# A change to a kernel

A Trainium2 kernel in Tile. Each change is traced through the code before it is run; then its result is given, and at the end why.

## The inputs

The reference program's inputs, by name, type and shape:

~~~text
x: float32 [12500, 256]
src: int32 [200000]
dst: int32 [200000]
L0_gnn_W_pre: float32 [256, 256]
L0_gnn_b_pre: float32 [256]
L0_gnn_W1: float32 [256, 256]
L0_gnn_b1: float32 [256]
L0_gnn_W2: float32 [256, 256]
L0_gnn_b2: float32 [256]
L0_gnn_W_post: float32 [256, 256]
L0_gnn_b_post: float32 [256]
L1_gnn_weight: float32 [256, 256]
L1_gnn_attn_l: float32 [4, 64]
L1_gnn_attn_r: float32 [4, 64]
~~~

## The kernel

This version passes the check below. Parts that the changes do not touch are left out, as marked.

~~~python
from contextlib import ExitStack
import concourse.bass as bass
import concourse.tile as tile
from concourse import mybir
from concourse._compat import with_exitstack
from concourse.masks import make_identity
F32 = mybir.dt.float32
BF16 = mybir.dt.bfloat16
I32 = mybir.dt.int32
AF = mybir.ActivationFunctionType
ALU = mybir.AluOpType
AX = mybir.AxisListType
PSUM = bass.MemoryType.PSUM
DRAM = bass.MemoryType.DRAM
P = 128
# ... lines 16 to 36 left out
):
    nc = tc.nc
    N, D = x.shape
    (E,) = src.shape
    H, C = attn_l.shape
    KC = D // P
    WT = 2
    WN = WT * P
    NW = -(-N // WN)
    NT = NW * WT
    ET = -(-E // P)
    EG = -(-ET // P)
    U = -(-E // (NW * P)) + 2
    assert EG * P >= ET + U and N <= E and D == H * C
    DA = D + 2 * H
    const = ctx.enter_context(tc.tile_pool(name="const", bufs=1))
    work = ctx.enter_context(tc.tile_pool(name="work", bufs=2))
    psum = ctx.enter_context(tc.tile_pool(name="psum", bufs=2, space=PSUM))
    dram = ctx.enter_context(tc.tile_pool(name="dram", bufs=1, space=DRAM))
# ... lines 56 to 61 left out
    nc.gpsimd.iota(iota_n, pattern=[[1, WN]], base=0, channel_multiplier=0,
                   allow_small_or_imprecise_dtypes=True)
    eps = const.tile([P, 1], F32, name="eps")
    nc.vector.memset(eps, EPS)
    src_t = const.tile([P, EG * P], I32, name="src_t")
# ... lines 67 to 71 left out
    rows = const.tile([P, NT, D], F32, name="rows")
# ... lines 73 to 80 left out
    with tc.tile_pool(name="prep", bufs=1) as prep:
        full = E // (P * P)
        whole, rest = divmod(E - full * P * P, P)
        def load_edges(e, pad, name):
# ... lines 85 to 89 left out
            at = full * P * P
# ... lines 91 to 124 left out
        lo = prep.tile([P, EG, NW], F32, name="lo")
        nc.gpsimd.iota(lo, pattern=[[0, EG], [WN, NW]], base=0, channel_multiplier=0,
                       allow_small_or_imprecise_dtypes=True)
        number = prep.tile([P, EG, NW], F32, name="number")
        nc.gpsimd.iota(number, pattern=[[P, EG], [0, NW]], base=0, channel_multiplier=1,
                       allow_small_or_imprecise_dtypes=True)
# ... lines 131 to 136 left out
        ends = prep.tile([P, EG, NW], F32, name="ends")
        nc.vector.scalar_tensor_tensor(ends, number, 1.0, may, op0=ALU.add, op1=ALU.mult)
# ... lines 139 to 154 left out
    with tc.tile_pool(name="deg", bufs=1) as deg:
# ... lines 156 to 168 left out
        B = 16
        for t0 in range(0, ET, B):
            n = min(B, ET - t0)
            hot_p = deg.tile([P, B, P], BF16, name="hot_p", bufs=2)
            hot_t = deg.tile([P, B, NT], BF16, name="hot_t", bufs=2)
# ... lines 174 to 181 left out
        nc.scalar.activation(root, count, AF.Sqrt, bias=1.0)
# ... lines 183 to 229 left out
    def add_edges(table):
        with tc.tile_pool(name="edges", bufs=2) as ep:
            for w in range(NW):
                why = "made on the chip from tile numbers, which are in these bounds"
                first = nc.values_load(bounds[0:1, 0, w:w + 1], min_val=0, max_val=ET - 1,
                                       skip_runtime_bounds_check_because=why)
                end = nc.values_load(bounds[0:1, 1, w:w + 1], min_val=0, max_val=ET,
                                     skip_runtime_bounds_check_because=why)
                with tc.For_i(first, end, U) as t:
# ... lines 239 to 244 left out
                    for j in range(U):
                        got = ep.tile([P, D], F32, name="got", bufs=16)
                        nc.gpsimd.indirect_dma_start(
                            out=got, out_offset=None, in_=table[:],
                            in_offset=bass.IndirectOffsetOnAxis(ap=frm[:, j:j + 1], axis=0))
                        hot = ep.tile([P, WN], F32, name="hot", bufs=4)
# ... lines 251 to 303 left out
        got = work.tile([P, WT, DA], F32, name="xa")
# ... lines 305 to 309 left out
    G = 7
    left = table3[:].rearrange("n (a h) -> (n a) h", h=H)
    with tc.tile_pool(name="att", bufs=2) as ap:
        for t0 in range(0, NT, G):
            g = min(G, NT - t0)
            xa = ap.tile([P, G, DA], F32, name="xg", bufs=3)
            al = ap.tile([P, G, H], F32, name="al", bufs=3)
            for j in range(g):
                nc.gpsimd.indirect_dma_start(
                    out=xa[:, j, :], out_offset=None, in_=table3[:],
                    in_offset=bass.IndirectOffsetOnAxis(ap=dst_i[:, t0 + j:t0 + j + 1], axis=0))
                nc.gpsimd.indirect_dma_start(
                    out=al[:, j, :], out_offset=None, in_=left,
                    in_offset=bass.IndirectOffsetOnAxis(ap=al_i[:, t0 + j:t0 + j + 1], axis=0))
# ... lines 324 to 336 left out
            res = ap.tile([P, G, D], F32, name="res", bufs=3)
            for j in range(g):
# ... lines 339 to 341 left out
                mix = ap.tile([P, C], F32, name="mix")
# ... lines 343 to 372 left out
):
    nc = tc.nc
    N, D = x.shape
    (E,) = src.shape
    H, C = attn_l.shape
    KC = D // P
    J = 14
    CE = J * P
    NCH = -(-E // CE)
    NT = -(-N // P)
    assert D == H * C
    M = 112
    LAG = 96
    OFF = 2 * LAG + P
# ... lines 387 to 390 left out
    DA = D + 2 * H
    DR = D + H
    G = 7
    NG = NT // G
    assert NG * G == NT
    nj = [min(J, -(-(E - c * CE) // P)) for c in range(NCH)]
    complete = [min(max((M * c - LAG) // P, 0), NT) for c in range(NCH)] + [NT]
    assert NCH <= P and complete[NCH - 1] >= NT - 2
    const = ctx.enter_context(tc.tile_pool(name="fconst", bufs=1))
    dram = ctx.enter_context(tc.tile_pool(name="fdram", bufs=1, space=DRAM))
    table1 = dram.tile([NT * P, D1], F32, name="ftable1")
    table2 = dram.tile([NT * P, D], F32, name="ftable2")
    kept_x = dram.tile([NT * P, D], F32, name="kept_x")
    AC = -(-N // CE)
# ... lines 405 to 413 stand in the diff
    iota_w = const.tile([P, P], F32, name="iota_w")
    nc.gpsimd.iota(iota_w, pattern=[[1, P]], base=0, channel_multiplier=0,
                   allow_small_or_imprecise_dtypes=True)
    eps = const.tile([P, 1], F32, name="feps")
    nc.vector.memset(eps, EPS)
    warm = const.tile([P, 1], F32, name="warm")
    nc.scalar.activation(warm, eps, AF.Sqrt)
    src_t = const.tile([P, NCH, J], I32, name="fsrc_t")
    to_t = const.tile([P, NCH, J], F32, name="to_t")
    offs = const.tile([1, NCH], I32, name="offs")
    dinv = const.tile([P, NT], F32, name="fdinv")
# ... lines 425 to 431 stand in the diff
    from_0 = const.tile([P, TW, J], F32, name="from_0")
    keeps = const.tile([NCH, 2], F32, name="keeps")
    counted = const.tile([1, 1], F32, name="fcounted")
    lane = const.tile([P, 1], F32, name="lane")
    nc.gpsimd.iota(lane, pattern=[[0, 1]], base=0, channel_multiplier=1,
                   allow_small_or_imprecise_dtypes=True)
    wf = const.tile([P, KC, D], F32, name="wf")
    bb = const.tile([2, D], F32, name="bb")
    with tc.tile_pool(name="fprep", bufs=1) as prep:
        LB = 16
        R = 2 * LB
        NL = 2 * LAG + P
        L = 7
        c_of = [0, 28, 56, 84, 105, NCH]
        NPT = len(c_of) - 1
        CP = [c_of[k + 1] - c_of[k] for k in range(NPT)]
        Q = [n // L for n in CP]
        I = J * max(Q)
        BLOCK = 4 * max(CP)
        JB = [min(BLOCK // n, J) for n in CP]
        NA = NT * P // LB
        AW = [(n * M + NL) // LB + 2 for n in CP]
        AW = [n + n % 2 for n in AW]
        assert all(n % L == 0 for n in CP) and M % LB == 0 and max(AW) <= 256
        a_of = [max(M * c - LAG, 0) // LB for c in c_of[:-1]]
        w_of = [0] + [((M * c - LAG) // P) // G * G for c in c_of[1:-1]] + [NT]
        last = E - (NCH - 1) * CE
        edges = ExitStack()
        rows_p = edges.enter_context(tc.tile_pool(name="frows", bufs=1))
        def load_edges(e, pad, name):
            t = rows_p.tile([NCH, CE], I32, name=name)
            if last < CE:
                nc.vector.memset(t[:, last:], pad)
            some = (NCH - 1) // 16 * 16
            for c0, c1 in ((0, some), (some, NCH - 1)):
                nc.sync.dma_start(t[c0:c1, :],
                                  e[c0 * CE:c1 * CE].rearrange("(c e) -> c e", e=CE))
# ... lines 469 to 502 left out
        nc.gpsimd.iota(iota_r, pattern=[[1, R], [0, BLOCK]], base=0, channel_multiplier=0,
                       allow_small_or_imprecise_dtypes=True)
# ... lines 505 to 512 left out
        nc.gpsimd.iota(iota_a, pattern=[[0, L], [1, max(AW)]], base=0, channel_multiplier=0,
                       allow_small_or_imprecise_dtypes=True)
        sel = prep.tile([2 * R, P // LB, P], F32, name="sel")
        nc.gpsimd.memset(sel, 0.0)
        for r0, base, keep in ((0, 0, [-1, LB - 1]), (R, LB, [1, -LB])):
# ... lines 518 to 527 left out
        near = rows_p.tile([NCH, CE], F32, name="near_f")
# ... lines 529 to 570 left out
        with tc.tile_pool(name="wpsum", bufs=2, space=PSUM) as psum:
# ... lines 572 to 589 left out
        with tc.tile_pool(name="fpsum", bufs=2, space=PSUM) as psum, \
                tc.tile_pool(name="cpsum", bufs=1, space=PSUM) as cpsum:
# ... lines 592 to 609 left out
            for k, q in enumerate(Q):
                nc.tensor.matmul(pa[:J * q, k, :], low_q[k].rearrange("c j q -> c (j q)"),
                                 by_kl[:, k, :], start=True, stop=True)
                nc.scalar.activation(a_bf[:J * q, k, :], pa[:J * q, k, :], AF.Copy,
                                     scale=1.0 / LB, bias=-float(a_of[k]))
# ... lines 615 to 627 left out
            def stats(g):
                w0 = g * G
# ... lines 630 to 638 left out
            def count_block(k, j0):
                m = min(JB[k], J - j0)
                n, q_n, rows = CP[k], Q[k], J * Q[k]
                hot = prep.tile([P, R * BLOCK], BF16, name="hot_r", bufs=2)
                hot = hot[:, :R * m * n].rearrange("p (r j c) -> p r j c", j=m, c=n)
                near = near_t[:, None, j0:j0 + m, c_of[k]:c_of[k + 1]]
# ... lines 645 to 648 left out
                    parts[k] = cpsum.tile([I, R, L], F32, name="tiles", bufs=2)[:rows]
# ... lines 650 to 655 left out
            def place(k):
                rows, aw = J * Q[k], AW[k]
                tiles = prep.tile([I, R, L], BF16, name="tiles_b", bufs=2)[:rows]
                nc.scalar.activation(tiles, parts[k], AF.Copy)
                hot = prep.tile([I, L * max(AW)], BF16, name="hot_n", bufs=2)
                hot = hot[:rows, :L * aw].rearrange("i (l a) -> i l a", a=aw)
# ... lines 662 to 670 left out
                w0, w1 = w_of[k], w_of[k + 1]
                nw = w1 - w0
# ... lines 673 to 688 left out
            def norms(k):
                w0, w1 = w_of[k], w_of[k + 1]
# ... lines 691 to 695 left out
            def scale(both):
# ... lines 697 to 704 left out
                for i in range(G):
# ... lines 706 to 711 left out
                    else:
                        nc.scalar.activation(h, h, AF.Relu, bias=nb[:, w:w + 1],
                                             scale=sc[:, w:w + 1])
# ... lines 715 to 718 left out
            n_stats, due, late = 1, [], None
# ... lines 720 to 724 left out
            for s, (k, j0) in enumerate(blocks):
# ... lines 726 to 732 left out
                if late is not None:
                    place(late)
                    late = None
                    due.append((s + 2, k - 1 if k and j0 == 0 else k))
                if j0 + JB[k] >= J:
                    late = k
# ... lines 739 to 748 left out
            place(late)
            due.append((len(blocks), late))
            while n_stats < NG or due:
                if to_scale and to_scale[0] + 1 < n_stats:
                    scale(False)
                one_more()
                if due:
                    norms(due.pop(0)[1])
            while to_scale:
                scale(True)
# ... lines 759 to 761 left out
        psum = wpsum.enter_context(tc.tile_pool(name="kpsum", bufs=1, space=PSUM))
# ... lines 763 to 765 left out
        some = prep.tile([P, 1], F32, name="degs")
        nc.vector.tensor_reduce(some, deg, AX.X, ALU.add)
        nc.tensor.transpose(pk[:, 1, :], some, ident)
        nc.vector.tensor_reduce(counted, pk[:, 1, :], AX.X, ALU.add)
        nc.vector.tensor_scalar(counted, counted, float(E + NT * P), None, op0=ALU.is_equal)
        wide = prep.tile([NCH, P], F32, name="wide")
        nc.vector.tensor_copy(wide, base.to_broadcast([NCH, P]))
# ... lines 773 to 779 stand in the diff
        nc.vector.tensor_copy(root_t, pr)
        nc.sync.dma_start(roots, root_t)
        wpsum.close()
    wb = const.tile([P, KC, D], F32, name="fwb")
    wo = const.tile([P, KC, D], F32, name="fwo")
    b2c = const.tile([P, KC], F32, name="fb2c")
    bob = const.tile([P, D], F32, name="fbob")
    wg = const.tile([P, KC, DA], F32, name="fwg")
    def check_chunks(work, psum):
        last = E - (NCH - 1) * CE
        far = work.tile([P, 2, NCH], F32, name="far2", bufs=1)
        nc.vector.tensor_reduce(far[:, 0, :], to_t, AX.X, ALU.min)
        c, (n, r) = NCH - 1, divmod(last, P)
        nc.vector.tensor_reduce(far[:, 1, :c], to_t[:, :c, :], AX.X, ALU.max)
        nc.vector.tensor_reduce(far[:, 1, c:], to_t[:, c, None, :n], AX.X, ALU.max)
        if r:
            nc.vector.tensor_tensor(far[:r, 1, c:], far[:r, 1, c:], to_t[:r, c, n:n + 1], ALU.max)
        pt = psum.tile([P, KC + 1, P], F32, name="fpt", bufs=1)
        for i in range(2):
            nc.tensor.transpose(pt[:NCH, i, :], far[:, i, :], ident)
        ends = work.tile([NCH, 2], F32, name="far_ends", bufs=1)
        nc.vector.tensor_reduce(ends[:, 0:1], pt[:NCH, 0, :], AX.X, ALU.min)
        nc.vector.tensor_reduce(ends[:, 1:2], pt[:NCH, 1, :], AX.X, ALU.max)
        nc.vector.tensor_scalar(ends[:, 0:1], ends[:, 0:1], 0.0, None, op0=ALU.is_ge)
        nc.vector.tensor_tensor(ends[:, 1:2], ends[:, 1:2], keeps[:, 1:2], ALU.is_lt)
        nc.vector.tensor_mul(ends[:, 0:1], ends[:, 0:1], ends[:, 1:2])
        nc.vector.tensor_mul(ends[:, 0:1], ends[:, 0:1], keeps[:, 0:1])
        nc.tensor.transpose(pt[:1, 2, :NCH], ends[:, 0:1], ident[:NCH, :NCH])
        kept = work.tile([1, 1], F32, name="n_kept", bufs=1)
        nc.vector.tensor_reduce(kept, pt[:1, 2, :NCH], AX.X, ALU.add)
        nc.vector.tensor_add(kept, kept, counted)
        nc.vector.tensor_scalar(bad_row, kept, -1.0, float(NCH + 1), op0=ALU.mult, op1=ALU.add)
    def first_chunk():
        n0 = (NT - TW) * P
        for i in range(TW):
            nc.vector.tensor_scalar(from_0[:, i, :], src_t[:, 0, :], float(n0 + i * P), None,
                                    op0=ALU.subtract)
        nc.vector.tensor_scalar(src_0, src_t[:, 0, :], n0 - 1, None, op0=ALU.min)
# ... lines 818 to 823 stand in the diff
        nc.scalar.dma_start(b2c, b2.rearrange("(k p) -> p k", p=P))
        nc.scalar.dma_start(bob, b_post.partition_broadcast(P))
        for i, a in enumerate((attn_r, attn_l)):
            ar = work.tile([P, D], F32, name="far", bufs=1)
            nc.scalar.dma_start(ar, a.rearrange("h c -> (h c)").partition_broadcast(P))
            for k in range(KC):
                prod = work.tile([P, H, C], F32, name="fprod", bufs=1)
                nc.vector.tensor_mul(prod.rearrange("p h c -> p (h c)"), wg[:, k, :D], ar)
                nc.vector.tensor_reduce(wg[:, k, D + i * H:D + (i + 1) * H], prod, AX.X,
                                        ALU.add)
    def convolve(ep, table, stride, width, ahead, with_sum, psum, prepare, finish, lacking=False):
        state = {"w": 0, "n": 0}
        due, taken = [], {}
        new_rows = [max(min(P, NT * P - P * w - BW), 0) for w in range(NT)]
        def at(t, step, fills=None, then=None):
            d = {"t": t, "n": state["n"], "step": step, "fills": fills, "then": then}
            state["n"] += 1
            due.append(d)
            return d
        def do(d):
            if d in due:
                due.remove(d)
                if d["fills"]:
                    if taken.get(d["fills"]) is not None:
                        do(taken[d["fills"]])
                    taken[d["fills"]] = d["then"]
                d["step"](d["t"])
        def run(now=None):
            while due:
                d = min(due, key=lambda d: (d["t"], d["n"]))
# ... lines 854 to 856 left out
        def new_buf():
            buf = work.tile([P, KC, LW_BUF], F32, name="buf", bufs=2)
            sbuf = work.tile([1, LW_BUF], F32, name="sbuf", bufs=2) if with_sum else None
# ... lines 860 to 866 left out
        def turn_sums(rows, i, v):
            for k in range(KC):
                nc.tensor.transpose(v["pt"][:, i * KC + k, :], rows[:, k * P:(k + 1) * P], ident)
            if with_sum:
                nc.tensor.transpose(v["ps"][:, i, :], rows[:, D:D + 1], ident)
        def new_turned(v):
            v["pt"] = psum.tile([P, 2 * KC, P], F32, name="fturn", bufs=1)
            if with_sum:
                v["ps"] = psum.tile([1, 2, P], F32, name="fsum", bufs=1)
        state["buf"], state["at"] = new_buf(), 0
        for n0 in range(0, BW, P):
            v, n = {}, min(P, BW - n0)
            new_turned(v)
            turn_sums(load_rows(n0, n), 0, v)
            nc.vector.tensor_copy(state["buf"][0][:, :, n0:n0 + n], v["pt"][:, :KC, :n])
            if with_sum:
                nc.vector.tensor_copy(state["buf"][1][:, n0:n0 + n], v["ps"][:, 0, :n])
        def ready(w):
            if w < NT:
# ... lines 886 to 897 stand in the diff
                                    to[:, :, None].to_broadcast([P, n, P]), ALU.is_equal)
        def hot_of(c):
            n = nj[c]
            h = ep.tile([P, J, P], F32, name="fhot", bufs=3)
            one_hots(h[:, :n, :], to_0 if lacking and c == 0 else to_t[:, c, :n])
            return h
        def late_sums():
# ... lines 905 to 907 left out
            assert stride == TW * P
            for i in range(TW):
                one_hots(froms[:, :, i * P:(i + 1) * P], from_0[:, i, :])
            px = psum.tile([P, KC, P], F32, name="fpt", bufs=1)
            for i in range(TW):
                for j in range(J):
                    nc.tensor.matmul(px[:, i, :], froms[:, j, i * P:(i + 1) * P], h[:, j, :],
                                     start=(j == 0), stop=(j == J - 1))
            many = work.tile([P, KC, P], F32, name="fz", bufs=2)
            nc.scalar.activation(many, px, AF.Copy)
            return many, [load_rows((NT - TW + i) * P, P) for i in range(TW)]
        def close(c, acc, t):
            sb = work.tile([P, width], F32, name="fsums", bufs=3)
            nc.scalar.activation(sb, acc, AF.Copy)
            v = {}
            near = c + 3 >= NCH
            def turn(_):
                new_turned(v)
                turn_sums(sb, 0, v)
                if complete[c + 1] > state["w"] and state["next"][1] is not None:
                    turn_sums(state["next"][1], 1, v)
            def add(now):
                buf, sbuf = state["buf"]
                off = nc.values_load(offs[0:1, c:c + 1], engines=(mybir.EngineType.DVE,),
                                     min_val=0, max_val=OFF,
                                     skip_runtime_bounds_check_because="clamped on the chip")
# ... lines 934 to 940 left out
            def shift(now):
# ... lines 942 to 945 left out
                pre, rows = state["next"]
                steps = finish(w, buf[:, :, a:a + P], sbuf[:, a:a + P] if with_sum else None, pre,
# ... lines 948 to 978 left out
        tiles = [(c, j) for c in range(NCH) for j in range(nj[c])]
        hots = {0: hot_of(0)}
        assert KC == TW
        for t, (c, j) in enumerate(tiles):
# ... lines 983 to 987 left out
            some = lacking and c == 0
            nc.gpsimd.indirect_dma_start(
                out=got, out_offset=None, in_=table[:(NT - TW) * P, :] if some else table[:],
                in_offset=bass.IndirectOffsetOnAxis(
                    ap=src_0[:, j:j + 1] if some else src_t[:, c, j:j + 1], axis=0))
            if j == 2 and some:
                late = late_sums()
            if j == (5 if some else 2) and c + 1 < NCH:
                hots[c + 1] = hot_of(c + 1)
            nc.tensor.matmul(acc, hots[c][:, j, :], got[:, :width], start=(j == 0),
                             stop=(j == nj[c] - 1 and not some))
            if some and j == nj[c] - 1:
                for i in range(TW):
                    nc.tensor.matmul(acc, late[0][:, i, :], late[1][i], start=False,
# ... lines 1002 to 1006 left out
    def in_psum(psum, w, name, shape, other, other_shape, bufs=1):
        if w + 1 < NT:
            return psum.tile(shape, F32, name=name, bufs=1)
        return psum.tile(other_shape, F32, name=other, bufs=bufs)
    def fills(w, name):
        return name if w + 1 < NT else name + "_last"
    def prepare1(work, w):
        fs = work.tile([2, P], F32, name="fins", bufs=4)
        nc.sync.dma_start(fs[1:2, :], root_t[w:w + 1, :])
        return fs
    def finish1(work, psum, w, buf, sbuf, fs):
        nc.vector.tensor_copy(fs[:1, :], sbuf[:, :P])
        v = {}
        def d():
            po = v["po"] = in_psum(psum, w, "fpo", [P, D], "facc", [P, D + 1], 3)[:, :D]
            for k in range(KC):
                nc.tensor.matmul(po, buf[:, k, :P], wf[:, k, :], start=(k == 0), stop=False)
            nc.tensor.matmul(po, fs, bb, start=False, stop=True)
        def e():
            o = work.tile([P, D], F32, name="fo", bufs=3)
            nc.scalar.activation(o, v["po"], AF.Relu, scale=dinv2[:, w:w + 1])
            nc.scalar.dma_start(table2[w * P:(w + 1) * P, :], o)
# ... lines 1029 to 1044 stand in the diff
        convolve(ep, table1, D1, D + 1, 4, True, psum, lambda w: prepare1(work, w),
                 lambda w, b, s, pre, _: finish1(work, psum, w, b, s, pre))
    def prepare2(work, w):
        n = min(P, N - w * P)
        rb = work.tile([P, P], F32, name="rb", bufs=3)
        nc.sync.dma_start(rb, roots[w:w + 1, :].rearrange("a p -> (a p)").partition_broadcast(P))
        xb = work.tile([P, D], F32, name="fxb", bufs=3)
# ... lines 1052 to 1055 left out
    def finish2(work, psum, w, buf, pre, bias):
        v = {"root": pre[0], "x": pre[1]}
        def d():
            pz = in_psum(psum, w, "fpz", [P, D], "facc", [P, D], 2)
# ... lines 1060 to 1064 left out
        def e():
            y = work.tile([P, KC, P], F32, name="fy", bufs=1)
            for m in range(KC):
                nc.vector.scalar_tensor_tensor(y[:, m, :], v["root"], b2c[:, m:m + 1],
                                               v["pz"][:, m, :], op0=ALU.mult, op1=ALU.add)
            v["z"] = work.tile([P, KC, P], F32, name="fz", bufs=2)
            nc.scalar.activation(v["z"], y, AF.Relu)
            nc.vector.tensor_add(v["x"], v["x"], bias)
        def f():
            po = v["po"] = in_psum(psum, w, "fpo", [P, D], "facc", [P, D], 2)
            for m in range(KC):
                nc.tensor.matmul(po, v["z"][:, m, :], wo[:, m, :], start=(m == 0),
                                 stop=(m == KC - 1))
        def g():
            x2 = v["x2"] = work.tile([P, D], F32, name="fx2", bufs=3)
            nc.vector.scalar_tensor_tensor(x2, v["po"], dinv[:, w:w + 1], v["x"],
                                           op0=ALU.mult, op1=ALU.add)
# ... lines 1082 to 1087 left out
            nc.scalar.activation(v["sc"], mv[:, 1:2], AF.Sqrt, bias=eps)
        def h():
            nc.vector.reciprocal(v["sc"], v["sc"])
            v["nb"] = work.tile([P, 1], F32, name="nb2")
            nc.vector.scalar_tensor_tensor(v["nb"], v["mv"][:, 0:1], -1.0, v["sc"],
                                           op0=ALU.mult, op1=ALU.mult)
            v["h"] = work.tile([P, D], F32, name="h2")
            nc.scalar.activation(v["h"], v["x2"], AF.Relu, bias=v["nb"], scale=v["sc"])
        def i():
            pt = v["pt2"] = in_psum(psum, w, "fpt", [P, KC, P], "fturn", [P, 2 * KC, P])
            for k in range(KC):
                nc.tensor.transpose(pt[:, k, :], v["h"][:, k * P:(k + 1) * P], ident)
        def k():
            v["ht"] = work.tile([P, KC, P], F32, name="ht2")
# ... lines 1102 to 1137 stand in the diff
        to_all = pool.tile([P, CE], I32, name="to_all", bufs=bufs)
        nc.sync.dma_start(to_all, dst[c * CE:(c + 1) * CE].partition_broadcast(P))
        return to_all
    def turn_hots(pool, c, to_all, bufs):
# ... lines 1142 to 1249 stand in the diff
                nc.sync.dma_start(out[n0:n0 + k * P, :].rearrange("(c p) d -> p c d", p=P),
                                  res[:, :k, :])
# ... lines 1252 to 1263 stand in the diff
        bad = flag.tile([1, 1], I32, name="bad")
        with ExitStack() as ctx:
            with tc.manual_schedule():
                fast_path(ctx, tc, bad, *args)
        n_bad = nc.values_load(bad[0:1, 0:1], min_val=0, max_val=1 << 20,
                               skip_runtime_bounds_check_because="a count of chunks")
        with tc.If(n_bad > 0):
            with ExitStack() as ctx:
                general_path(ctx, tc, *args)
_INS = ['x', 'src', 'dst', 'L0_gnn_W_pre', 'L0_gnn_b_pre', 'L0_gnn_W1', 'L0_gnn_b1', 'L0_gnn_W2',
# ... lines 1274 to 1276 left out
def kernel(**inputs):
# ... lines 1278 to 1282 left out
    for name in _INS:
        a = _np.ascontiguousarray(inputs[name])
        arrays[f"in_{name}_dram"] = a
        args.append(nc.dram_tensor(f"in_{name}_dram", a.shape, mybir.dt.from_np(a.dtype), kind="ExternalInput").ap())
    for i, (shape, dtype) in enumerate(_OUTS):
        dt = mybir.dt.from_np(_np.dtype(dtype))
        args.append(nc.dram_tensor(f"out_{i}_dram", shape, dt, kind="ExternalOutput").ap())
# ... lines 1290 to 1293 left out
~~~

## The check

Each version is built for the chip and then run in the instruction-level simulator with its race detector on. The run must end, and the outputs must be finite and agree with the reference within bounds. A version can fail by a data race, a semaphore race, a deadlock, NaN or inf, wrong values, a read of memory that it has not written, or a refusal by the build. The simulator fills memory that was never written with NaN and refuses most reads of bytes that still belong to an earlier tile. Tile gives a tile its slot at its first write; tiles of one tag take their slots in the order in which the code first writes them, while other ready work may be reordered; a deadlock over slots is found when the kernel is built. The race detector takes semaphore waits and drains, with what follows from them, as order. Queue order serves between TensorE's matmuls and transposes, except in the row-tile case below; on another engine it does not order a compute instruction's write after an earlier compute instruction's read, whatever the distance. It also counts as data races, when nothing orders them, two engines on one PSUM bank and 32-partition quadrant, reads included; two matmuls from different row tiles of one tiling mode into one bank and quadrant; and two Pool instructions in which different Q7 cores both read or both write the same 16 partitions, the cores being counted from each operand's start partition. A wait on an engine's compute instruction covers its earlier compute instructions. Most reads of SBUF or PSUM bytes last written under another tensor's name are refused, padding included.

## Change 1, to the kernel above

~~~diff
--- before.py
+++ after.py
@@ -405,9 +405,10 @@
     XW = (M * (AC - 1) + OFF + P - 1) // P + 1
     assert AC * J == NT and AC * CE <= E and XW < NT
     table_r = dram.tile([XW * P, DR], F32, name="table_r")
-    table_l = dram.tile([NT * P, H], F32, name="table_l")
-    LW = 3
-    table_e = dram.tile([NT * P, H], F32, name="table_e")
+    lo_rows = dram.tile([NT, P], BF16, name="lo_rows")
+    STAGES = [(0, 18), (18, 36), (36, 54), (54, 72), (72, 84)]
+    LATE = STAGES[-1][1]
+    NL_W = NT - LATE
     roots = dram.tile([NT, P], F32, name="roots")
     ident = const.tile([P, P], F32, name="fident")
     make_identity(nc, ident)
@@ -425,7 +426,8 @@
     dinv2 = const.tile([P, NT], F32, name="fdinv2")
     root_t = const.tile([NT, P], F32, name="root_t")
     base_b = const.tile([P, NCH], F32, name="base_b")
-    row_i = const.tile([P, AC], I32, name="row_i")
+    base_i = const.tile([1, AC], I32, name="base_i")
+    hi_t = const.tile([P, NT], F32, name="hi_t")
     TW = 2
     src_0 = const.tile([P, J], I32, name="src_0")
     to_0 = const.tile([P, J], F32, name="to_0")
@@ -773,7 +775,7 @@
         pb = psum.tile([P, NCH], F32, name="fb")
         nc.tensor.matmul(pb, wide, ident[:NCH, :NCH], start=True, stop=True)
         nc.vector.tensor_copy(base_b, pb)
-        nc.vector.tensor_scalar(row_i, base_b[:, :AC], lane, float(XW * P - 1), op0=ALU.add,
+        nc.vector.tensor_scalar(base_i, base_b[0:1, :AC], 0.0, float((XW - 1) * P), op0=ALU.max,
                                 op1=ALU.min)
         pr = psum.tile([NT, P], F32, name="fr")
         nc.tensor.transpose(pr, root, ident)
@@ -818,6 +820,17 @@
         nc.vector.tensor_scalar(to_0, from_0[:, 0, :], 0.0, float(NOWHERE), op0=ALU.is_ge,
                                 op1=ALU.mult)
         nc.vector.tensor_add(to_0, to_0, to_t[:, 0, :])
+    def split_sources(work):
+        r = work.tile([NT, P], I32, name="lo_r", bufs=1)
+        nc.sync.dma_start(r, src[:NT * P].rearrange("(t p) -> t p", p=P))
+        nc.vector.tensor_scalar(r, r, P - 1, None, op0=ALU.bitwise_and)
+        lo = work.tile([NT, P], BF16, name="lo_b", bufs=1)
+        nc.vector.tensor_copy(lo, r)
+        nc.sync.dma_start(lo_rows, lo)
+        h = work.tile([P, NT], I32, name="hi_i", bufs=1)
+        nc.vector.tensor_scalar(h, src_t[:, :AC, :].rearrange("p c j -> p (c j)"),
+                                P.bit_length() - 1, None, op0=ALU.arith_shift_right)
+        nc.vector.tensor_copy(hi_t, h)
     def load_late(work):
         for t, w in ((wb, w2), (wo, w_post), (wg[:, :, :D], w_gat)):
             nc.scalar.dma_start(t, w.rearrange("(k p) n -> p k n", p=P))
@@ -886,12 +899,14 @@
                 n = new_rows[w]
                 state["next"] = prepare(w), load_rows(P * w + BW, n) if n else None
         ready(0)
-        const_p = psum.tile([P, P if with_sum else P + D], F32, name="iota_p", bufs=1)
+        const_p = psum.tile([P, P if with_sum else P + D + 1], F32, name="iota_p", bufs=1)
         iota_p = const_p[:, :P]
         nc.vector.tensor_copy(iota_p, iota_w)
         if not with_sum:
-            state["bias"] = const_p[:, P:]
+            state["bias"] = const_p[:, P:P + D]
             nc.vector.tensor_copy(state["bias"], bob)
+            in_banks["iota"], in_banks["lane"] = iota_p, const_p[:, P + D:]
+            nc.vector.tensor_copy(in_banks["lane"], lane)
         def one_hots(h, to):
             n = to.shape[1]
             nc.vector.tensor_tensor(h, iota_p[:, None, :].to_broadcast([P, n, P]),
@@ -1029,16 +1044,18 @@
             if w == 0:
                 load_late(work)
                 first_chunk()
+                split_sources(work)
                 check_chunks(work, psum)
         return [(6, d, fills(w, "fpo")), (10, e, None)]
     ap = ctx.enter_context(tc.tile_pool(name="fatt", bufs=2))
     rows = [ap.tile([P, DR], F32, name="rows", bufs=AC) for c in range(AC)]
     EARLY = 2
     FROM = 40
-    assert J % G == 0 and FROM > XW + 2 and FROM + J < NT - LW
-    lates = {w: ap.tile([P, DA], F32, name="fxl", bufs=LW) for w in range(NT - LW, NT)}
-    early = [ap.tile([P, G, DR], F32, name="fxe", bufs=J // G) for g in range(J // G)]
-    hot_l = [ap.tile([P, CE], F32, name="hot_l", bufs=LW) for i in range(LW)]
+    assert J % G == 0 and FROM > XW + 18 and FROM + J < NT
+    early = [ap.tile([P, G, D], F32, name="fxe", bufs=J // G) for g in range(J // G)]
+    l_all = ap.tile([P, NT, H], F32, name="l_all", bufs=1)
+    al = ap.tile([P, NT, H], F32, name="al_all", bufs=1)
+    in_banks = {}
     with tc.tile_pool(name="psum1", bufs=1, space=PSUM) as psum, \
             tc.tile_pool(name="edges1", bufs=1) as ep, \
             tc.tile_pool(name="fwork1", bufs=2) as work:
@@ -1102,36 +1119,38 @@
             nc.scalar.activation(v["ht"], v["pt2"][:, :KC, :], AF.Copy)
         d0 = 0 if w < XW else DR
         def q():
-            px = in_psum(psum, w, "fpx", [P, DA], "iota_p", [P, P + D])
-            px = v["px"] = px[:, d0:] if w + 1 < NT else px[:, :H]
+            px = in_psum(psum, w, "fpx", [P, 512], "iota_p", [P, P + D + 1])
+            px = v["px"] = px[:, :DA - d0]
             for k in range(KC):
                 nc.tensor.matmul(px, v["ht"][:, k, :], wg[:, k, d0:],
                                  start=(k == 0), stop=(k == KC - 1))
         def r():
-            if w < NT - LW:
-                xa = work.tile([P, DA], F32, name="fxa")
-            else:
-                xa = lates[w]
-            nc.scalar.activation(xa[:, d0:], v["px"], AF.Copy)
-            nc.scalar.dma_start(table_l[w * P:(w + 1) * P, :], xa[:, DR:])
-            if w < NT - LW:
-                nc.scalar.dma_start(table_e[w * P:(w + 1) * P, :], xa[:, DR:])
             if w < XW:
-                nc.scalar.dma_start(table_r[w * P:(w + 1) * P, :], xa[:, :DR])
+                xa = work.tile([P, DR], F32, name="fxa", bufs=1)
+                nc.scalar.activation(xa, v["px"][:, :DR], AF.Copy)
+                nc.scalar.dma_start(table_r[w * P:(w + 1) * P, :], xa)
+            nc.scalar.activation(l_all[:, w, :], v["px"][:, DR - d0:], AF.Copy)
         steps = [(6, d, fills(w, "fpz")), (8, e, None), (12, f, fills(w, "fpo")), (14, g, None),
                  (16, h, None), (20, i, fills(w, "fpt")), (22, k, None),
                  (26, q, fills(w, "fpx")), (28, r, None)]
         t = w - FROM
         if 0 <= t < J:
-            if t == 0:
-                own_rows(0)
             def ends():
-                px = v["ends"] = in_psum(psum, w, "fpx", [P, DA], None, None)[:, :DR]
-                nc.tensor.matmul(px, hot_t[0][:, t * P:(t + 1) * P], rows[0], start=True,
+                px = v["ends"] = in_psum(psum, w, "fpx", [P, 512], None, None)[:, :D]
+                nc.tensor.matmul(px, hot_t[0][:, t * P:(t + 1) * P], rows[0][:, :D], start=True,
                                  stop=True)
             def copied():
                 nc.scalar.activation(early[t // G][:, t % G, :], v["ends"], AF.Copy)
             steps += [(32, ends, "fpx"), (34, copied, None)]
+        o = steps[-1][0] + 2
+        if w == XW + 2:
+            steps.append((o, own_rows, None))
+            steps.append((o + 2, next_hot, None))
+        for _ in range(0 if w < XW + 4 else 1 if w < STAGES[-2][1] + 1 else 2):
+            if todo and todo[0][0] <= w:
+                _, product, taken = todo.pop(0)
+                steps += [(o, lambda f=product: f(psum), "fpx"), (o + 2, lambda f=taken: f(work), None)]
+                o += 4
         return steps
     hot_t = {}
     def load_ends(pool, c, bufs):
@@ -1142,108 +1161,171 @@
         hot_t[c] = pool.tile([P, CE], F32, name="hot_t", bufs=bufs)
         nc.vector.tensor_scalar(hot_t[c], to_all, base_b[:, c:c + 1], lane,
                                 op0=ALU.subtract, op1=ALU.is_equal)
-    def own_rows(c):
-        nc.gpsimd.indirect_dma_start(
-            out=rows[c], out_offset=None, in_=table_r[:],
-            in_offset=bass.IndirectOffsetOnAxis(ap=row_i[:, c:c + 1], axis=0))
+    def own_rows():
+        for c in range(AC):
+            at = nc.values_load(base_i[0:1, c:c + 1], engines=(mybir.EngineType.SP,), min_val=0,
+                                max_val=(XW - 1) * P,
+                                skip_runtime_bounds_check_because="clamped on the chip")
+            nc.sync.dma_start(rows[c], table_r[bass.ds(at, P), :])
+    hot_of, coming, todo = {}, [], []
+    def load_lo(pool, c, bufs):
+        lo = pool.tile([P, CE], BF16, name="lo_all", bufs=bufs)
+        nc.sync.dma_start(lo, lo_rows[c * J:(c + 1) * J, :].rearrange("t p -> (t p)")
+                          .partition_broadcast(P))
+        return lo
+    def next_hot():
+        if not coming:
+            return
+        key, row = coming.pop(0)
+        hot = hot_of[key] = ap.tile([P, CE], F32, name="hot_s", bufs=2)
+        s, c = key
+        nc.vector.scalar_tensor_tensor(hot, row[0], base_b[:, c:c + 1] if s == "ends" else 0.0,
+                                       in_banks["lane"].to_broadcast([P, CE]),
+                                       op0=ALU.subtract, op1=ALU.is_equal)
+        if coming:
+            coming[0][1].append(coming[0][1].pop()())
+    def stage_parts(work):
+        def ends_part(c):
+            z = {}
+            def product(psum):
+                z["p"] = psum.tile([P, 512], F32, name="fpx", bufs=1)[:, :J * H]
+                z["p"] = z["p"].rearrange("p (t h) -> p t h", h=H)
+                for j in range(J):
+                    nc.tensor.matmul(z["p"][:, j, :], hot_of["ends", c][:, j * P:(j + 1) * P],
+                                     rows[c][:, D:], start=True, stop=True)
+            def taken(work):
+                nc.scalar.activation(al[:, c * J:(c + 1) * J, :], z["p"], AF.Copy)
+                next_hot()
+            return XW + 4, product, taken
+        def al_part(s, c, b):
+            w0, w1 = STAGES[s]
+            nw, t0, z = w1 - w0, c * J + b * G, {}
+            def product(psum):
+                z["p"] = psum.tile([P, 512], F32, name="fpx", bufs=1)[:, :G * nw * H]
+                z["p"] = z["p"].rearrange("p (t w h) -> p t w h", t=G, h=H)
+                for i in range(G):
+                    j = b * G + i
+                    nc.tensor.matmul(z["p"][:, i, :, :], hot_of[s, c][:, j * P:(j + 1) * P],
+                                     l_all[:, w0:w1, :], start=True, stop=True)
+            def taken(work):
+                add_picked(work, z["p"], w0, w1, t0, in_banks["iota"])
+                if b == 0 or (s, c) == (len(STAGES) - 1, AC - 1):
+                    next_hot()
+            return w1 + 1, product, taken
+        todo.extend(ends_part(c) for c in range(AC))
+        todo.extend(al_part(s, c, b) for s in range(len(STAGES)) for c in range(AC)
+                    for b in range(J // G))
+        for s in ["ends"] + list(range(len(STAGES))) + ["late"]:
+            for c in range(AC if s != "late" else 2):
+                coming.append(((s, c), [(lambda c=c: load_ends(work, c, 1)) if s == "ends" else
+                                        (lambda c=c: load_lo(work, c, 1))]))
+        coming[0][1].append(coming[0][1].pop()())
+    def add_picked(pool, z, w0, w1, t0, iota):
+        n, nw = z.shape[1], w1 - w0
+        mask = pool.tile([P, G, max(b - a for a, b in STAGES)], F32, name="fmask", bufs=1)
+        mask = mask[:, :n, :nw]
+        nc.vector.tensor_tensor(mask, iota[:, None, w0:w1].to_broadcast([P, n, nw]),
+                                hi_t[:, t0:t0 + n, None].to_broadcast([P, n, nw]), ALU.is_equal)
+        nc.vector.tensor_tensor(z, z, mask[:, :, :, None].to_broadcast([P, n, nw, H]), ALU.mult)
+        some = pool.tile([P, G, H], F32, name="fsome", bufs=1)[:, :n, :]
+        nc.vector.tensor_reduce(some, z.rearrange("p t w h -> p t h w"), AX.X, ALU.add)
+        o = al[:, t0:t0 + n, :]
+        nc.vector.tensor_add(o, o, some)
     with tc.tile_pool(name="psum2", bufs=1, space=PSUM) as psum, \
             tc.tile_pool(name="edges2", bufs=1) as ep, \
             tc.tile_pool(name="fwork2", bufs=2) as work:
         for c in range(EARLY):
             turn_hots(ap, c, load_ends(work, c, 1), EARLY)
-        none = work.tile([P, LW, H], F32, name="none", bufs=1)
-        nc.vector.memset(none, 0.0)
-        nc.sync.dma_start(table_e[(NT - LW) * P:, :].rearrange("(w p) h -> p w h", p=P), none)
-        from_all = work.tile([P, CE], I32, name="to_all", bufs=1)
-        nc.sync.dma_start(from_all, src[:CE].partition_broadcast(P))
-        for i in range(LW):
-            nc.vector.tensor_scalar(hot_l[i], from_all, float((NT - LW + i) * P), lane,
-                                    op0=ALU.subtract, op1=ALU.is_equal)
+        stage_parts(work)
         convolve(ep, table2, D, D, 4, False, psum, lambda w: prepare2(work, w),
                  lambda w, b, s, pre, bias: finish2(work, psum, w, b, pre, bias), True)
-        for c in range(1, AC):
-            own_rows(c)
     with tc.tile_pool(name="fmixes", bufs=2) as mp, \
             tc.tile_pool(name="apsum", bufs=1, space=PSUM) as psum:
-        late = {c: load_ends(mp, c, 3) for c in range(EARLY, EARLY + 3)}
+        late = {c: load_ends(mp, c, 2) for c in range(EARLY, EARLY + 2)}
+        los = {c: load_lo(mp, c, 2) for c in range(2, 4)}
+        assert not todo and not coming
+        hot_a = {c: hot_of["late", c] for c in range(2)}
         def turn_late(c):
             if c in late:
-                turn_hots(mp, c, late[c], 3)
-                if c + 3 < AC:
-                    late[c + 3] = load_ends(mp, c + 3, 3)
-        ends, kept = {}, {}
+                turn_hots(ap, c, late[c], EARLY)
+                if c + 2 < AC:
+                    late[c + 2] = load_ends(mp, c + 2, 2)
+        def turn_lo(c):
+            if c in los:
+                hot_a[c] = mp.tile([P, CE], F32, name="hot_a", bufs=2)
+                nc.vector.tensor_scalar(hot_a[c], los[c], lane, None, op0=ALU.is_equal)
+                if c + 2 < AC:
+                    los[c + 2] = load_lo(mp, c + 2, 2)
+        ends, kept, shares = {}, {}, {}
         groups = [(t, G) for t in range(0, NT - G, G)] + [(NT - G, 4), (NT - 3, 3)]
-        assert G == 7 and J % G == 0
+        batches = [(0, 4), (4, 8), (8, 12), (12, 15)]
+        assert G == 7 and J % G == 0 and len(groups) == batches[-1][1]
         def keep(g):
             t0, n = groups[g]
             kept[g] = mp.tile([P, G, D], F32, name="fxr", bufs=3)
             nc.sync.dma_start(kept[g][:, :n, :], kept_x[t0 * P:(t0 + n) * P, :].rearrange(
                 "(c p) d -> p c d", p=P))
-        def missing(g):
-            px = psum.tile([P, G, H], F32, name="lacks", bufs=1)
-            for i in range(G):
-                t = groups[g][0] + i
-                for k in range(LW):
-                    nc.tensor.matmul(px[:, i, :], hot_l[k][:, t * P:(t + 1) * P],
-                                     lates[NT - LW + k][:, DR:], start=(k == 0),
-                                     stop=(k == LW - 1))
-            return px
         def ends_of(g):
             t0, n = groups[g]
             if t0 < J:
                 ends[g] = early[g]
-                if g + 1 == J // G:
-                    turn_late(1)
                 return
-            xa = ends[g] = mp.tile([P, G, DR], F32, name="fxg", bufs=4)
+            xa = ends[g] = mp.tile([P, G, D], F32, name="fxg", bufs=6)
             for i in range(n):
                 c, j = divmod(t0 + i, J)
-                if j == 0:
-                    turn_late(c + 1)
-                px = psum.tile([P, DR], F32, name="fends", bufs=2)
-                nc.tensor.matmul(px, hot_t[c][:, j * P:(j + 1) * P], rows[c], start=True,
+                px = psum.tile([P, D], F32, name="fends", bufs=2)
+                nc.tensor.matmul(px, hot_t[c][:, j * P:(j + 1) * P], rows[c][:, :D], start=True,
                                  stop=True)
                 nc.scalar.activation(xa[:, i, :], px, AF.Copy)
-        def mix(g):
-            (t0, n), xa, xr = groups[g], ends.pop(g)[:, :groups[g][1], :], kept.pop(g)
-            xr = xr[:, :n, :]
-            al = mp.tile([P, G, H], F32, name="fal", bufs=4)
+        def late_al(g):
+            t0, n = groups[g]
+            z = psum.tile([P, G * NL_W * H], F32, name="flate", bufs=2)[:, :n * NL_W * H]
+            z = z.rearrange("p (t w h) -> p t w h", t=n, h=H)
             for i in range(n):
                 c, j = divmod(t0 + i, J)
-                nc.gpsimd.indirect_dma_start(
-                    out=al[:, i, :], out_offset=None, in_=(table_l if c else table_e)[:],
-                    in_offset=bass.IndirectOffsetOnAxis(ap=src_t[:, c, j:j + 1], axis=0))
-            s = mp.tile([P, G, H], F32, name="fs")[:, :n, :]
-            nc.vector.tensor_add(s, al[:, :n, :], xa[:, :, D:])
-            if t0 < J:
-                nc.vector.tensor_add(s, s, missing(g))
+                nc.tensor.matmul(z[:, i, :, :], hot_a[c][:, j * P:(j + 1) * P],
+                                 l_all[:, LATE:, :], start=True, stop=True)
+            add_picked(mp, z, LATE, NT, t0, iota_w)
+        def softmax(b):
+            t0 = groups[batches[b][0]][0]
+            n = min(4 * G, NT - t0)
+            s = al[:, t0:t0 + n, :]
             nc.vector.scalar_tensor_tensor(s, s, SLOPE, s, op0=ALU.mult, op1=ALU.max)
-            m = mp.tile([P, G], F32, name="fm")[:, :n]
+            m = mp.tile([P, 4 * G], F32, name="fm")[:, :n]
             nc.vector.tensor_reduce(m, s, AX.X, ALU.max)
             nc.vector.tensor_sub(s, s, m[:, :, None].to_broadcast([P, n, H]))
             nc.scalar.activation(s, s, AF.Exp)
             nc.vector.tensor_reduce(m, s, AX.X, ALU.add)
             nc.vector.reciprocal(m, m)
-            share = psum.tile([P, G, H], F32, name="share", bufs=1)[:, :n, :]
-            nc.vector.tensor_mul(share, s, m[:, :, None].to_broadcast([P, n, H]))
-            xh = xa[:, :, :D].rearrange("p g (h c) -> p g h c", h=H)
-            h2 = H // 2
-            near = mp.tile([P, h2, G, C], F32, name="near")[:, :, :n, :]
+            nc.vector.tensor_mul(s, s, m[:, :, None].to_broadcast([P, n, H]))
+        h2 = H // 2
+        def shared(g):
+            (t0, n), xa = groups[g], ends[g]
+            near = shares[g] = mp.tile([P, h2, G, C], F32, name="near", bufs=2)
+            for i in range(n):
+                for h in range(h2):
+                    nc.scalar.activation(near[:, h, i, :], xa[:, i, h * C:(h + 1) * C], AF.Copy,
+                                         scale=al[:, t0 + i, h:h + 1])
+        def mix(g):
+            (t0, n), xa, xr = groups[g], ends.pop(g)[:, :groups[g][1], :], kept.pop(g)
+            near, xr = shares.pop(g)[:, :, :n, :], xr[:, :n, :]
+            share = psum.tile([P, G, h2], F32, name="share", bufs=1)[:, :n, :]
+            nc.vector.tensor_copy(share, al[:, t0:t0 + n, h2:])
             far = psum.tile([P, h2, 512], F32, name="far", bufs=1)
             far = far[:, :, :n * C].rearrange("p h (g c) -> p h g c", c=C)
-            for v, o in ((near, 0), (far, h2)):
-                nc.vector.tensor_mul(v.rearrange("p h g c -> p g h c"), xh[:, :, o:o + h2, :],
-                                     share[:, :, o:o + h2, None].to_broadcast([P, n, h2, C]))
+            nc.vector.tensor_mul(far.rearrange("p h g c -> p g h c"),
+                                 xa[:, :, h2 * C:].rearrange("p g (h c) -> p g h c", h=h2),
+                                 share[:, :, :, None].to_broadcast([P, n, h2, C]))
             some = mp.tile([P, G, C], F32, name="some")[:, :n, :]
             nc.vector.tensor_add(some, near[:, 0], far[:, 0])
             more = psum.tile([P, G, C], F32, name="more", bufs=1)[:, :n, :]
             nc.vector.tensor_add(more, near[:, 1], far[:, 1])
-            mixed = psum.tile([P, G, C], F32, name="fmix", bufs=1)[:, :n, :]
+            mixed = mp.tile([P, G, C], F32, name="fmix")[:, :n, :]
             nc.vector.tensor_add(mixed, some, more)
             res = mp.tile([P, G, D], F32, name="fres", bufs=2)[:, :n, :]
-            nc.vector.tensor_add(res.rearrange("p g (h c) -> p g h c", h=H),
-                                 xr.rearrange("p g (h c) -> p g h c", h=H),
-                                 mixed[:, :, None, :].to_broadcast([P, n, H, C]))
+            nc.gpsimd.tensor_tensor(res.rearrange("p g (h c) -> p g h c", h=H),
+                                    xr.rearrange("p g (h c) -> p g h c", h=H),
+                                    mixed[:, :, None, :].to_broadcast([P, n, H, C]), ALU.add)
             n0, n1 = t0 * P, min((t0 + n) * P, N)
             k, r = divmod(n1 - n0, P)
             if k:
@@ -1252,12 +1334,37 @@
             if r:
                 nc.sync.dma_start(out[n0 + k * P:n1, :], res[:r, k, :])
         assert H == 4
-        for g in range(len(groups) + 2):
-            if g < len(groups):
-                keep(g)
-                ends_of(g)
-            if g >= 2:
-                mix(g - 2)
+        NG1 = len(groups)
+        for g in range(3):
+            keep(g)
+        for g in range(4):
+            late_al(g)
+            ends_of(g)
+        softmax(0)
+        for c in range(2, 4):
+            turn_late(c)
+            turn_lo(c)
+        for g in range(4, 8):
+            ends_of(g)
+        shared(0)
+        for g in range(NG1):
+            if g + 1 < NG1:
+                shared(g + 1) if g + 1 not in [b[0] for b in batches] else None
+            mix(g)
+            if g + 3 < NG1:
+                keep(g + 3)
+            if g + 4 < NG1:
+                late_al(g + 4)
+                if g % 2:
+                    turn_lo(g // 2 + 4)
+            for b in range(1, len(batches)):
+                if g + 1 == batches[b][0]:
+                    softmax(b)
+                    shared(g + 1)
+            if g + 8 < NG1:
+                if g % 2 == 0:
+                    turn_late(g // 2 + 4)
+                ends_of(g + 8)
 def kernel_body(tc, *args):
     nc = tc.nc
     with tc.tile_pool(name="flag", bufs=1) as flag:
~~~

### Trace

1. The diff in order:
- DRAM: `table_l`/`table_e` go, `lo_rows` [NT,P] BF16 comes, with `STAGES`, `LATE`, `NL_W`.
- Const: `row_i` goes; `base_i` and `hi_t` come.
- `split_sources` writes `lo_rows` and `hi_t`; it is called at w == 0 of pass 1.
- `iota_p` bank grows by a lane column; `in_banks` names its parts.
- `ap` pool: `lates`, `hot_l` go; `l_all`, `al`, `hot_s` come; `early` shrinks to D.
- `finish2`: `fpx` becomes [P,512]; stage products join the steps.
- `own_rows` becomes dynamic SP loads.
- New: `load_lo`, `next_hot`, `stage_parts`, `add_picked`.
- Final phase: tags `fxg` (6), `hot_a`, `lo_all`, `flate`, `fmask`, `near`; Pool adds the result; new loop order.

2. Sizes. `len(groups) == 15` gives (NT-7)/7 = 13, so NT = 98 and AC = 7. KC == TW == 2 gives D = 256, with H = 4, C = 64, DR = 260, DA = 264. XW = 1119//128 + 1 = 9, and 40 > 27 holds. `complete[NCH-1] >= 96`, together with `NCH-105` divisible by 7, gives NCH = 112.

3. `own_rows`: does a row reach past `table_r`? The clamp is (9-1)*128 = 1024, and 1024+128 = 1152 = 9*128 rows. It runs at offset 30 of w = 11; w = 8 wrote its rows at its own offset 28, and Tile tracks the DRAM tile. Closed.

4. `split_sources`: `P.bit_length() - 1` is 7, so `hi_t` is src>>7; the low part is src&127, exact in BF16. Column c*J+j of `hi_t` and row c*J+j of `lo_rows` name the same edges. Both are written in pass 1, before pass 2 reads them. Closed.

5. `l_all`: for w < 9, `px[:, 260:264]`; later d0 = 260 and `px[:, 0:4]`. Both are the attn_l columns. Could padded rows of w = 97 put NaN into a product? The removed `missing` already used every partition of that window as a matmul operand, and its inputs are unchanged. Closed by the same producer, since `h` covers all rows.

6. Stage parts: is `todo` empty, and before `iota_p` is retaken at w = 97? Seven ends parts go at w = 13..19. Stage 0 has 14 parts, w = 20..33; stage 1, w = 37..50; stage 2, w = 55..68. Stage 3 at two a window takes w = 73..79, and stage 4 takes w = 85..91. So `in_banks` has no reader near w = 97. `coming` holds 7+35+2 = 44 entries; `next_hot` runs 1+7+35+1 = 44 times. Both asserts hold.

7. `hot_s`, two slots: (4,5) in A, (4,6) in B, late 0 in A after the first product of (4,6), late 1 in B after its second. Each overwritten tile has had its last product. `lo_all` and `to_all` with one slot are refilled only after `turn_hots` or `next_hot` has read them. Closed.

8. PSUM. The stage product is 7*18*4 = 504 columns, within 512. Each matmul starts and stops on disjoint columns, so the Trainium skill's PSUM page (`first_mm` clears bits, not data) leaves earlier columns intact. The final phase has `fends` 2, `flate` 2, `share` 1, `far` 2, `more` 1: eight banks. `add_picked` gives VectorE one PSUM tensor input per instruction. `mixed` is now SBUF, so the GpSimd add touches no PSUM, as that page requires.

9. SBUF in the final phase, bytes per partition. `mp`: `fxg` 43008, `hot_a` 14336, `to_all` 14336, `lo_all` 7168, `near` 7168, `fxr` 21504, `fres` 14336, `some` 3584, `fmix` 3584, small ones 896; total 129920. `ap`: 7392+14336+3136+14336+14336 = 53536. Printed constants are about 27008. The sum of 210464 is under about 212,800 by about 2,300. Undeclared lines could add little; the printed ones fit.

10. `softmax` ranges are 0..28, 28..56, 56..84, 84..98. `softmax(3)` runs at g = 11, after `late_al(14)` at g = 10. `hot_a[4]` at g = 1 replaces chunk 2 after `late_al(5)`. `fxr` with 3 slots: `keep(g+3)` follows `mix(g)`, which fits exactly. `hot_t`: `turn_late(4)` at g = 0 follows groups 4 and 5. Closed.

11. `fxg`, `bufs=6`. Groups 0 and 1 take `early`. Before the loop, `ends_of(2)`, (3), then (4) to (7) write six `fxg` tiles: all slots are held. At g = 0 come `shared(1)`, `mix(0)`, `keep(3)`, `late_al(4)`, `turn_late(4)`, then `ends_of(8)`, the seventh tile. Is group 2's slot free by then? Its readers are `shared(2)`, issued at g = 1, and `mix(2)`, issued at g = 2. Neither has been issued. At g = 1 the live groups would be 2..9, eight tiles for six slots; a middle trip, g = 4, wants 5..12, again eight.

12. Can the wait resolve? `nc.scalar.activation(xa[:, i, :], px, AF.Copy)` of group 8 is on ScalarE and needs the slot. The release needs `shared(2)`, also on ScalarE and later in the code, then `mix(2)` on VectorE, which reads `near` from it. In code order, ScalarE waits for its own later instruction: a cycle. To open it by reordering, `shared(2)` would have to move in front of the blocked copy, and later TensorE or VectorE work would have to overtake too. With such reordering no further cycle appears, since `mix(2)` needs only `softmax(0)` and group 2's tile.

13. Which holds here? The fast path is under `tc.manual_schedule()`. The printed `do(d)` runs the consumer in `taken` before refilling a tag, which is needed only when written order is kept. The neighbouring rings `fxr`, `hot_a`, `hot_t` and the former `fxg` (4 slots for 3 live groups) all fit written order. The scheduler's internals are not printed, so this is strong but not certain.

14. Weighing: the other new accesses close. The slot demand of step 11 exceeds `bufs=6` on the first loop trip, and under a kept order the build should find a slot deadlock. A pass remains possible only if ready ScalarE work may overtake the blocked copy.

Verdict before the run: it deadlocks (chance of passing: 30 in 100).

### Result

The version deadlocked.

~~~text
DeadlockException: Deadlock detected!
Tile fxg_25134 (needed by I-25137, InstActivation from kernel.py::1279) is waiting for a slot of tag 'fxg' (without tag= or offset=, a tile's tag is its name) of pool 'fmixes' (bufs=6); all of that tag's slots are held by fxg_24901, fxg_24937, fxg_24983, fxg_25005, fxg_25027, fxg_25049.
Tile fends_25141 (needed by I-25142, InstMatmult from kernel.py::1277) is waiting for a slot of tag 'fends' (without tag= or offset=, a tile's tag is its name) of pool 'apsum' (bufs=2); all of that tag's slots are held by fends_25135, fends_25138.
Tile lo_all_25202 (needed by I-25203, InstDMACopy from kernel.py::1173) is waiting for a slot of tag 'lo_all' (without tag= or offset=, a tile's tag is its name) of pool 'fmixes' (bufs=2); all of that tag's slots are held by lo_all_24973, lo_all_24981.
If the tiles on a line above must be live at the same time, raise bufs= for their tag or give some of them another tag.
  line 1397, in kernel: with tile.TileContext(nc) as tc:
~~~

## Trying a fix

Steps 11 to 13 found this fault. `fxg_25134` is the seventh tile, written by `ends_of(8)`; the six named holders carry groups 2 to 7, against `bufs=6`. The waits of `fends_25141` and `lo_all_25202` follow from that block. The look-ahead must be six groups.

~~~diff
--- before.py
+++ after.py
@@ -1362,8 +1362,8 @@
                     softmax(b)
                     shared(g + 1)
-            if g + 8 < NG1:
+            if 8 <= g + 6 < NG1:
                 if g % 2 == 0:
-                    turn_late(g // 2 + 4)
-                ends_of(g + 8)
+                    turn_late(g // 2 + 3)
+                ends_of(g + 6)
 def kernel_body(tc, *args):
     nc = tc.nc
~~~

`ends_of(8)` now follows `mix(2)`, so groups 3 to 8 hold exactly six slots, and later trips repeat that. Chunks 4, 5 and 6 are turned at g = 2, 4 and 6, just before groups 8, 10 and 12 and after the last use of the `hot_t` slots they replace. Groups 8 to 14 are each made once. No space is added. The remaining risk is the narrow SBUF total or a race that the deadlock hid; a pass is likelier. Chance of passing: 77 in 100.

The patched version passed the check.

The patched version passed the simulator check and was not run on a chip. The patch cures the fault and adds no order beyond what the six slots need. It gives up two trips of look-ahead: group 8 is made at g = 2, not g = 0. "The look-ahead must be six groups" is too strong: six is the most that `bufs=6` allows at that place, and less would also fit. No other place needs mending.

## Why change 1 failed

Part of the deciding rule stands in the section on the check, and the message reports the case: a tile gets its slot at its first write, first writes of one tag follow the code, and a wait for a slot that cannot resolve is found while building; here it cannot resolve because under `tc.manual_schedule()` ScalarE keeps its written order, with `shared(2)` behind the blocked copy. Before the change, `fxg` had four slots, and the loop wrote `ends_of(g)` and then `mix(g - 2)`, so at most three groups were live.

On a chip. The build stops while the instructions are being ordered, so no program exists and nothing reaches a chip.

The trace in hindsight. The verdict before the run was right. Step 11 decided it. Step 12 is false where it says "`mix(2)` needs only `softmax(0)` and group 2's tile": `mix` also takes `kept.pop(g)` and `shares.pop(g)`. Step 2's NCH = 112 does not follow from the two conditions cited there, which with `NCH <= P` also admit 119 and 126; step 9's total leans on it. Step 13 rested partly on a guess about the unprinted scheduler. The result settles that doubt: `shared(2)` did not overtake the blocked copy. The patched version also shows that the SBUF and PSUM space fits, as its repair alters neither total, though not that step 9's figure is exact.

To carry over. When a software-pipelined loop under manual scheduling runs a producer further ahead, count at each first write of its tag, on the first trip and on the later ones, the new tile and the earlier tiles whose last reader is not yet written, those filled before the loop included. Where the count exceeds `bufs`, the slot can come free only if that reader may overtake the blocked work.
